# A change to a kernel

A Trainium2 kernel in raw Bass. Each change is traced through the code before it is run; then its result is given, and at the end why.

## The inputs

The reference program's inputs, by name, type and shape:

~~~text
x: float32 [384, 1024]
src: int32 [6528]
dst: int32 [6528]
edge_type_5: int32 [6528]
L0_gnn_edge_type_weights: float32 [4]
L0_gnn_wq: float32 [1024, 1024]
L0_gnn_bq: float32 [1024]
L0_gnn_wk: float32 [1024, 1024]
L0_gnn_bk: float32 [1024]
L0_gnn_wv: float32 [1024, 1024]
L0_gnn_bv: float32 [1024]
L0_gnn_wiq: float32 [1024, 1024]
L0_gnn_biq: float32 [1024]
L0_gnn_wik: float32 [1024, 1024]
L0_gnn_bik: float32 [1024]
L0_gnn_wiv: float32 [1024, 1024]
L0_gnn_biv: float32 [1024]
L0_gnn_wo: float32 [1024, 1024]
L0_gnn_bo: float32 [1024]
~~~

## The kernel

This version passes the check below. Parts that the changes do not touch are left out, as marked.

~~~python
from contextlib import ExitStack
import numpy as np
import concourse.bass as bass
from concourse import mybir
F32 = mybir.dt.float32
F32R = mybir.dt.float32r
F16 = mybir.dt.float16
BF16 = mybir.dt.bfloat16
I32 = mybir.dt.int32
ALU = mybir.AluOpType
ACT = mybir.ActivationFunctionType
P = 128
N = 384
F = 1024
H = 16
D = F // H
NT = N // P
KT = F // P
PAIRS = H // 2
E = 6528
ET = E // P
EG = 4
GROUPS = -(-ET // EG)
DST_ROW = 64
NW = 3 + 3 + 1
SLABS = NW * KT
HALF = 512
GS = F // HALF
KS = KT // GS
RAW = 3
RING = 4
AHEAD = RING - 1
EPS = 1e-5
LOW = -3.0e38
SCALE = 1.0 / float(np.sqrt(D))
UNWRITTEN = -1.0
assert SCALE == 0.125 and H * D == F and ET * P == E
V0, VV0, Q0, K0, QK0, O0 = 0, KT, 2 * KT, 3 * KT, 4 * KT, 6 * KT
BQ, BK, BV, BIQ, BIK, BIV = (n * KT for n in range(6))
WARM = [18, 4, 3]
TILES_AHEAD = 3
UNITS_FROM = 2
CHAIN = (NT + ET) // 2
LATE = CHAIN - NT
UNIT_ORDER = [6, 0, 7, 1, 8, 2, 9, 3, 10, 4, 11, 5, 12]
assert 2 * CHAIN == NT + ET and LATE == 6 * EG and sorted(UNIT_ORDER) == list(range(GROUPS))
LO_ALL = QK0 + TILES_AHEAD + 3
def tiles_of(group):
    return range(group * EG, min((group + 1) * EG, ET))
def gat_kernel(nc, slabs, x, edge_cols, edge_rows, edge_weights, biases, bo, out):
    with ExitStack() as ctx:
        def sb(name, shape, dt):
            return ctx.enter_context(nc.sbuf_tensor(name, shape, dt))
        def sem(name):
            return ctx.enter_context(nc.semaphore(name))
# ... lines 56 to 78 left out
        rows_i = sb("rows_i", [ET, 2, P], I32)
        rows = sb("rows", [ET, 2, P], F32)
        key_row = sb("key_row", [ET, P], F32)
        key = sb("key", [P, ET], F32)
# ... lines 83 to 94 left out
        above = sb("above", [P, P], F16)
        ident = sb("ident", [P, P], F32)
        ew = sb("ew", [P, 4], F32)
        sp = sb("sp", [P, 5, 4], F32)
# ... lines 99 to 111 left out
        head_out = work2[:, NT * N:(NT + 1) * N]
        probs = [[prob[:, 0], prob[:, 1]],
                 [prob[:, 2], work2[:, 0:NT * N].rearrange("p (t n) -> p t n", n=N)]]
        mask_late = prob[:, 1]
        mask_part = prob[:, 0]
        cells = [nc.dram_tensor(f"cells{c}", (N * N + P, 1), F32) for c in range(2)]
        key_rows = nc.dram_tensor("key_rows", (1, E), F32)
        def key_copy(pos):
            first, n = [(work2, 0), (work2, 4), (work2, 8), (work, 0), (work, 4), (work, 8), (prob, 19), (prob, 23),
                        (prob, 3), (prob, 7), (prob, 11), (prob, 15), (prob, 0)][pos], len(tiles_of(UNIT_ORDER[pos])) * P
            flat = prob[:, :, :, :].rearrange("p a t n -> p (a t n)") if first[0] is prob else first[0]
            return flat[:, first[1] * P:first[1] * P + n]
        def cell_rows(c):
            return cells[c][0:N * N, :].rearrange("(t p n) a -> p t (n a)", p=P, n=N)
        banks = ctx.enter_context(nc.psum_tensor("banks", [P, 8, HALF], F32))
        bank = [banks[:, i, :] for i in range(8)]
        h_bank = [bank[4], bank[7], bank[3], bank[5], bank[0], bank[1], bank[2], bank[4]]
        tile_bank = bank[6:8]
        v2_bank = [bank[3:6], bank[0:3]]
        pair_bank = bank[6]
        head_bank = bank[7]
        cut = HALF + HALF // 2
        out_pieces = [(0, n, slice(0, HALF), bank[b][:, :]) for n, b in enumerate((6, 3, 4))]
        out_pieces += [(1, n, slice(HALF, F), bank[b][:, :]) for n, b in enumerate((5, 0))]
        out_pieces += [(1, 2, slice(HALF, cut), bank[1][:, 0:cut - HALF]), (1, 2, slice(cut, F), bank[2][:, 0:F - cut])]
        edges_in, rows_in, small_in, y_in = sem("edges_in"), sem("rows_in"), sem("small_in"), sem("y_in")
        ew_in = sem("ew_in")
        x_in = [[sem(f"x_in{t}_{b}") for b in range(2)] for t in range(NT)]
        slab_in = [sem(f"slab_in{r}") for r in range(RAW)]
        const_step, iota_ok, above_ok = sem("const_step"), sem("iota_ok"), sem("above_ok")
        dump_ok, ident_ok, fill_ok = sem("dump_ok"), sem("ident_ok"), sem("fill_ok")
        edge_step, rows_ok, key_row_ok, keys_out, later_ok, value_ok = (
            sem("edge_step"), sem("rows_ok"), sem("key_row_ok"), sem("keys_out"), sem("later_ok"), sem("value_ok"))
        keys_in = [sem(f"keys_in{i}") for i in range(GROUPS)]
        value_step, live_ok, cell_ok = sem("value_step"), sem("live_ok"), sem("cell_ok")
        filled = sem("filled")
        scattered = [sem(f"scattered{c}") for c in range(2)]
        mask_in = sem("mask_in")
        sp_step, sp_in, sp_exp, sp_ln, sp_ok = sem("sp_step"), sem("sp_in"), sem("sp_exp"), sem("sp_ln"), sem("sp_ok")
        mask_step, mask_ok = sem("mask_step"), sem("mask_ok")
        stats_step, stats_agg, var_ok, rstd_ok, shift_ok, h_ok = (
            sem("stats_step"), sem("stats_agg"), sem("var_ok"), sem("rstd_ok"), sem("shift_ok"), sem("h_ok"))
        h_step, h_last_ok = sem("h_step"), sem("h_last_ok")
        h_turned, h_hi, h_lo = sem("h_turned"), sem("h_hi"), sem("h_lo")
        half_hi, half_lo, early_hi = sem("half_hi"), sem("half_lo"), sem("early_hi")
        slab_hi, slab_lo, slab_lo_dve, slab_used = sem("slab_hi"), sem("slab_lo"), sem("slab_lo_dve"), sem("slab_used")
        tile_hi, tile_lo = sem("tile_hi"), sem("tile_lo")
        v2_done, v2_hi, v2_lo = sem("v2_done"), sem("v2_hi"), sem("v2_lo")
        score_done, masked = sem("score_done"), sem("masked")
        exp_done, inv_ok, prob_ok = sem("exp_done"), sem("inv_ok"), sem("prob_ok")
        pt_done, pt_done_high = sem("pt_done"), sem("pt_done_high")
        pt_hi_ok, pt_lo_ok = sem("pt_hi_ok"), sem("pt_lo_ok")
        head_done, half_ok, head_sum, head_hi, head_lo = (
            sem("head_done"), sem("half_ok"), sem("head_sum"), sem("head_hi"), sem("head_lo"))
        y_ok, out_done, out_ok, stored = sem("y_ok"), sem("out_done"), sem("out_ok"), sem("stored")
        def score_bank(c):
            return bank[c]
        def in_halves(h):
            return h < H - 4
        def pt_place(h, m):
            if not in_halves(h):
                return bank[m][:, 0:N]
            own = slice(h % 2 * NT * D, (h % 2 + 1) * NT * D)
            return banks[:, 2 * m:2 * m + 2, own].rearrange("p x (n d) -> p x n d", d=D)
        def pt_as_placed(pt, h, m):
            return pt[:, m, :].rearrange("p (n x d) -> p x n d", x=2, d=D) if in_halves(h) else pt[:, m, :]
        block = ctx.enter_context(nc.Block())
        def tile_place(t):
            stage, j = t // KT, t % KT
            if stage < 3:
                hi, lo, b = [(b_hi, b_lo, BV), (b_hi, b_lo, BQ), (c_hi, c_lo, BK)][stage]
                return hi[:, j, :], lo[:, j, :], b + j, tile_bank[t % 2]
            pair = (t - 3 * KT) // 2
            hi, lo, b = [(q2_hi, q2_lo, BIQ), (k2_hi, k2_lo, BIK)][t % 2]
            return hi[:, pair % 2, :], lo[:, pair % 2, :], b + pair, bank[7] if t - 3 * KT in (1, 3) else pair_bank
        def split_place(s):
            j = s - O0 - KS
            if j < 0:
                return w_hi[:, s % RING, :], w_lo[:, s % RING, :]
            hi, lo = (b_hi, b_lo) if j < 3 else (c_hi, c_lo)
            part = slice(j % 3 * F, (j % 3 + 1) * F)
            return tuple(a[:, :, :].rearrange("p k n -> p (k n)")[:, part] for a in (hi, lo))
        def wait_split_place(eng, s):
            if s >= O0 + KS:
                eng.wait_ge(slab_used, O0)
            elif s >= RING:
                eng.wait_ge(slab_used, s - RING + 1)
        def lo_by_vector(s):
            return 2 <= s < LO_ALL
        def lo_count(s):
            return sum(lo_by_vector(r) == lo_by_vector(s) for r in range(s + 1))
        def wait_lo(eng, s):
            eng.wait_ge(slab_lo_dve if lo_by_vector(s) else slab_lo, lo_count(s))
        def slabs_of_step(j):
            return [range(38 + 2 * j, 39 + 2 * j), range(39 + 2 * j, 40 + 2 * j)] if j < PAIRS - 2 else [
                range(50 + 3 * (j - 6), 51 + 3 * (j - 6)), range(51 + 3 * (j - 6), 53 + 3 * (j - 6))]
        def chunk_at(j, n, x):
            return 6 * j + 2 * n + x
        def slab_of(t):
            return t if t < KT else t + KT
        def rows_of(h):
            own = (h % 2) * D
            return slice(own, own + D), slice(D - own, 2 * D - own)
        assert [s for j in range(PAIRS) for part in slabs_of_step(j) for s in part] == list(
            range(QK0 + TILES_AHEAD + AHEAD, SLABS))
        @block.sync
        def _(sp_eng):
            for t in range(NT):
                sp_eng.dma_start(x_sb[:, t, 0:HALF], x[t * P:(t + 1) * P, 0:HALF]).then_inc(x_in[t][0], 16)
            def load_keys(pos):
                unit = UNIT_ORDER[pos]
                part = key_rows[0:1, unit * EG * P:(unit * EG + len(tiles_of(unit))) * P]
                sp_eng.dma_start(key_copy(pos), part.to_broadcast([P, len(tiles_of(unit)) * P])).then_inc(
                    keys_in[pos], 16)
            for s in range(SLABS):
# ... lines 227 to 253 left out
                if s == Q0 + 2:
# ... lines 255 to 258 left out
                    sp_eng.dma_start(bo_sb, bo.rearrange("(a n) -> a n", a=1).to_broadcast([P, F])).then_inc(y_in, 16)
            for i, (_, n, cols_out, _) in enumerate(out_pieces):
                sp_eng.wait_ge(out_ok, i + 1)
                sp_eng.dma_start(out[n * P:(n + 1) * P, cols_out], y[:, n, cols_out]).then_inc(stored, 16)
            sp_eng.wait_ge(stored, 16 * len(out_pieces))
        @block.gpsimd
        def _(pool):
            nc.gpsimd.iota(iota[:], pattern=[[1, N]], base=0, channel_multiplier=0,
                           allow_small_or_imprecise_dtypes=True).then_inc(iota_ok, 1)
            nc.gpsimd.memset(above[:], 1.0).then_inc(const_step, 1)
            nc.gpsimd.memset(ident[:], 0.0).then_inc(const_step, 1)
            nc.gpsimd.memset(minus_half[:], -0.5).then_inc(const_step, 1)
            nc.gpsimd.iota(dump[:], pattern=[[0, ET]], base=N * N, channel_multiplier=1,
# ... lines 272 to 276 left out
            nc.gpsimd.affine_select(out=above[:], in_=above[:], compare_op=ALU.is_gt, fill=0.0,
                                    base=0, pattern=[[1, P]], channel_multiplier=-1).then_inc(above_ok, 1)
            nc.gpsimd.affine_select(out=ident[:], in_=ident[:], compare_op=ALU.not_equal, fill=1.0,
                                    base=0, pattern=[[-1, P]], channel_multiplier=1).then_inc(ident_ok, 1)
            for c in range(2):
# ... lines 282 to 286 left out
            def split_lo(s):
                pool.wait_ge(slab_hi, s)
                hi, lo = split_place(s)
                nc.gpsimd.tensor_tensor(lo, raw[:, s % RAW, :], hi.bitcast(F32), ALU.subtract).then_inc(slab_lo, 1)
            def pair_lo_part(pair):
                pool.wait_ge(head_hi, pair + 1)
                nc.gpsimd.tensor_tensor(a_lo[:, pair, :], head_out, a_hi[:, pair, :].bitcast(F32),
                                        ALU.subtract).then_inc(head_lo, 1)
# ... lines 295 to 318 left out
            pool.wait_ge(rows_in, 32)
            nc.gpsimd.tensor_copy(rows[:], rows_i[:]).then_inc(rows_ok, 1)
            pool.wait_ge(rows_ok, 1)
            nc.gpsimd.tensor_scalar(key_row[:], rows[:, 0, :], float(N), 0.0, ALU.mult, ALU.add).then_inc(rows_ok, 1)
            pool.wait_ge(rows_ok, 2)
            nc.gpsimd.tensor_tensor(key_row[:], key_row[:], rows[:, 1, :], ALU.add).then_inc(key_row_ok, 1)
            done = 0
            while done < 2 * CHAIN:
                scatter(done // 2, done % 2)
                done += 1
            for c in range(2):
                pool.wait_ge(scattered[c], 16 * CHAIN)
                pool.dma_start((mask, mask_late)[c], cell_rows(c)).then_inc(mask_in, 16)
            def norm_part(j, n):
                for x in range(2):
                    c = 2 * n + x
                    pool.wait_ge(inv_ok, chunk_at(j, n, x) + 1)
                    nc.gpsimd.tensor_scalar(probs[j % 2][x][:, n, :], probs[j % 2][x][:, n, :],
                                            row_inv[:, j % 2, c:c + 1], 1.0, ALU.mult, ALU.mult).then_inc(prob_ok, 1)
            for j in range(PAIRS):
                first, second = slabs_of_step(j)
                norm_part(j, 0)
                norm_part(j, 1)
                if j >= 2:
                    pair_lo_part(j - 2)
                for s in first:
                    split_lo(s)
                norm_part(j, 2)
# ... lines 347 to 349 left out
        def _(act):
            def split_hi(s):
                act.wait_ge(slab_in[s % RAW], 16 * (s // RAW + 1))
                wait_split_place(act, s)
                nc.scalar.activation(split_place(s)[0], raw[:, s % RAW, :], ACT.Copy).then_inc(slab_hi, 1)
            def tile_hi_part(t):
                hi, _, b, psum = tile_place(t)
                act.wait_ge(slab_used, slab_of(t) + 1)
                nc.scalar.activation(hi, psum[:, 0:N], ACT.Identity, bias=bias[:, b:b + 1]).then_inc(tile_hi, 1)
            def first_slab_hi():
                half = slice(0, HALF)
                act.wait_ge(slab_in[0], 16)
                nc.scalar.activation(w_hi[:, 0, half], raw[:, 0, half], ACT.Copy).then_inc(half_hi, 1)
            for t in range(NT):
                act.dma_start(x_sb[:, t, HALF:F], x[t * P:(t + 1) * P, HALF:F]).then_inc(x_in[t][1], 16)
            for t in range(NT):
                if t == NT - 1:
                    first_slab_hi()
                if t < NT - 1:
                    act.wait_ge(shift_ok, t + 1)
                    nc.scalar.activation(x_sb[:, t, :], x_sb[:, t, :], ACT.Relu, scale=rstd[:, t:t + 1],
                                         bias=shift[:, t:t + 1]).then_inc(h_ok, 1)
                else:
                    act.wait_ge(h_step, 1)
                    act.wait_ge(rstd_ok, NT)
                    for part in (slice(0, HALF // 2), slice(HALF // 2, HALF)):
                        nc.scalar.activation(x_sb[:, t, part], x_sb[:, t, part], ACT.Copy,
                                             scale=rstd[:, t:t + 1]).then_inc(h_ok, 1)
            for k in range(KT):
                act.wait_ge(h_turned, k + 1)
                nc.scalar.activation(a_hi[:, k, :], h_bank[k][:, 0:N], ACT.Copy).then_inc(h_hi, 1)
                if k == KT // 2:
                    split_hi(1)
            for s in range(2, AHEAD):
                split_hi(s)
            act.wait_ge(sp_in, 1)
            nc.scalar.activation(sp[:, 2, :], sp[:, 1, :], ACT.Exp).then_inc(sp_exp, 1)
            act.wait_ge(small_in, 16)
            for s in range(QK0 + TILES_AHEAD):
                if s < 2:
                    tile_hi_part(s)
                split_hi(s + AHEAD)
                if s < VV0:
                    if s >= 2:
                        tile_hi_part(s)
                    if s == 0:
                        act.wait_ge(sp_exp, 1)
                        nc.scalar.activation(sp[:, 3, :], sp[:, 2, :], ACT.Ln, bias=1.0).then_inc(sp_ln, 1)
                    if s == 2:
                        act.wait_ge(sp_ln, 1)
                        nc.scalar.activation(sp[:, 2, 0:3], minus_half[:], ACT.Exp).then_inc(sp_exp, 1)
                elif s < Q0:
                    g, k = (s - VV0) // KS, (s - VV0) % KS
                    if k == KS - 1:
                        for t in range(NT):
                            if t < NT - 1:
                                act.wait_ge(v2_done, g * (NT - 1) + t + 1)
                            else:
                                act.wait_ge(slab_used, s + 1)
                            pairs = PAIRS // GS
                            nc.scalar.activation(
                                v2[:, t, g * pairs:(g + 1) * pairs, 0:4:3, :],
                                v2_bank[g][t][:, :].rearrange("p (a b d) -> p a b d", b=2, d=D),
                                ACT.Copy).then_inc(v2_hi, 1)
                else:
                    tile_hi_part(s - KT)
            def pair_hi_part(pair):
                act.wait_ge(head_sum, 2 * pair + 2)
                nc.scalar.activation(a_hi[:, pair, :], head_out, ACT.Copy).then_inc(head_hi, 1)
            def exp_part(j, n):
                for x in range(2):
                    c = 2 * n + x
                    act.wait_ge(masked, chunk_at(j, n, x) + 1)
                    nc.scalar.activation(probs[j % 2][x][:, n, :], probs[j % 2][x][:, n, :], ACT.Exp, scale=-1.0,
                                         bias=neg_max[:, j % 2, c:c + 1],
                                         accum_out=row_sum[:, j % 2, c:c + 1]).then_inc(exp_done, 1)
            def pt_hi_part(h, m):
                if in_halves(h):
                    both = h // 2 * 2 * NT + 2 * (m + 1)
                    act.wait_ge(pt_done, both)
                    act.wait_ge(pt_done_high, both)
                    if h % 2 == 1:
                        act.wait_ge(head_done, h)
                else:
                    act.wait_ge(pt_done, h * NT + m + 1)
                nc.scalar.activation(pt_as_placed(pt_hi, h, m), pt_place(h, m), ACT.Copy).then_inc(pt_hi_ok, 1)
            def half_part(h):
                own, other = rows_of(h)
                act.wait_ge(head_done, h + 1)
                b = BIV + h // 2
                nc.scalar.activation(half_sum[own, :], head_bank[other, 0:N], ACT.Identity,
                                     bias=bias[own, b:b + 1]).then_inc(half_ok, 1)
            for j in range(PAIRS + 1):
                first, second = slabs_of_step(j) if j < PAIRS else ((), ())
                h = 2 * (j - 1)
                if j >= 2:
                    half_part(h - 1)
                if j < PAIRS:
                    exp_part(j, 0)
                    exp_part(j, 1)
                if j >= 1:
                    for m in range(NT):
                        pt_hi_part(h, m)
                if j >= 2:
                    pair_hi_part(j - 2)
                for s in first:
                    split_hi(s)
                if j < PAIRS - 1:
                    tile_hi_part(3 * KT + 3 + 2 * j)
                if j >= 1:
                    half_part(h)
                if j < PAIRS:
# ... lines 462 to 472 left out
        def _(dve):
            def edge_keys():
                dve.wait_ge(edges_in, 16)
                nc.vector.tensor_copy(cols[:], cols_i[:, 0:2, :]).then_inc(edge_step, 1)
                nc.vector.tensor_scalar(type3[:], cols_i[:, 2, :], 3, None, ALU.add).then_inc(edge_step, 1)
                dve.wait_ge(edge_step, 2)
                nc.vector.scalar_tensor_tensor(key[:], cols[:, 0, :], float(N), cols[:, 1, :],
                                               op0=ALU.mult, op1=ALU.add).then_inc(edge_step, 1)
                nc.vector.tensor_scalar(cls_e[:], type3[:], 3, None, ALU.bitwise_and).then_inc(edge_step, 1)
                dve.wait_ge(dump_ok, 1)
                dve.wait_ge(edge_step, 4)
                nc.vector.tensor_tensor(key_dump[:], key[:], dump[:], ALU.subtract).then_inc(edge_step, 1)
            def edge_sign():
                dve.wait_ge(ew_in, 16)
                nc.vector.tensor_scalar(sp[:, 0, :], ew[:], -1.0, None, ALU.mult).then_inc(sp_step, 1)
                nc.vector.tensor_scalar(sp[:, 4, :], ew[:], 0.0, None, ALU.max).then_inc(sp_step, 1)
                dve.wait_ge(sp_step, 1)
                nc.vector.tensor_tensor(sp[:, 1, :], sp[:, 0, :], ew[:], ALU.min).then_inc(sp_in, 1)
            def shift_part(t):
                dve.wait_ge(rstd_ok, t + 1)
                nc.vector.scalar_tensor_tensor(shift[:, t:t + 1], mean_var[:, t, 0:1], -1.0, rstd[:, t:t + 1],
                                               op0=ALU.mult, op1=ALU.mult).then_inc(shift_ok, 1)
            def edge_unit_later(pos):
                tiles = tiles_of(UNIT_ORDER[pos])
                dve.wait_ge(keys_in[pos], 16)
                dve.wait_ge(above_ok, 1)
                for i, t in enumerate(tiles):
                    turn = pos * EG + i
                    if turn >= 2:
                        dve.wait_ge(later_ok, turn - 1)
                    nc.vector.scalar_tensor_tensor(
                        junk[:, turn % 2, :], key_copy(pos)[:, i * P:(i + 1) * P], key[:, t:t + 1], above[:],
                        op0=ALU.is_equal, op1=ALU.mult, accum_out=later[:, t:t + 1]).then_inc(later_ok, 1)
            def edge_unit_cells(pos):
                tiles = tiles_of(UNIT_ORDER[pos])
                a, b = tiles[0], tiles[-1] + 1
                dve.wait_ge(later_ok, min(pos * EG + EG, ET))
                nc.vector.scalar_tensor_tensor(live[:, a:b], later[:, a:b], 0.0, key_dump[:, a:b],
                                               op0=ALU.is_equal, op1=ALU.mult).then_inc(live_ok, 1)
                dve.wait_ge(live_ok, pos + 1)
                nc.vector.tensor_tensor(cell[:, a:b], live[:, a:b], dump[:, a:b], ALU.add).then_inc(cell_ok, 1)
            def edge_unit(pos):
                edge_unit_later(pos)
                edge_unit_cells(pos)
            def edge_values():
# ... lines 518 to 525 left out
                for c in range(1, 4):
                    last, into = value_part[:, (c - 1) % 2, :], value if c == 3 else value_part[:, c % 2, :]
                    dve.wait_ge(value_step, 2 * c - 1)
                    nc.vector.tensor_scalar(live[:], cls_e[:], float(c), sp[:, 1, c:c + 1], ALU.is_equal,
                                            ALU.mult).then_inc(value_step, 1)
                    dve.wait_ge(value_step, 2 * c)
                    nc.vector.tensor_tensor(into[:, :], live[:], last, ALU.add).then_inc(
                        value_step if c < 3 else value_ok, 1)
                dve.wait_ge(value_ok, 1)
            for t in range(NT):
                for b in range(2):
                    dve.wait_ge(x_in[t][b], 16)
                    nc.vector.bn_stats(stats[:, t, b, :], x_sb[:, t, b * HALF:(b + 1) * HALF]).then_inc(stats_step, 1)
                    if t >= 1 and b == 0:
                        shift_part(t - 1)
                dve.wait_ge(stats_step, 2 * (t + 1))
# ... lines 542 to 553 left out
            def tile_lo_part(t):
                hi, lo, b, psum = tile_place(t)
                dve.wait_ge(tile_hi, t + 1)
                nc.vector.scalar_tensor_tensor(lo, psum[:, 0:N], bias[:, b:b + 1], hi.bitcast(F32),
                                               op0=ALU.add, op1=ALU.subtract).then_inc(tile_lo, 1)
            def pair_lo_part(pair):
                dve.wait_ge(head_hi, pair + 1)
                nc.vector.tensor_tensor(a_lo[:, pair, :], head_out, a_hi[:, pair, :].bitcast(F32),
                                        ALU.subtract).then_inc(head_lo, 1)
            def split_lo(s):
                dve.wait_ge(slab_hi, s)
                hi, lo = split_place(s)
                nc.vector.tensor_tensor(lo, raw[:, s % RAW, :], hi.bitcast(F32), ALU.subtract).then_inc(slab_lo_dve, 1)
            def build_mask():
                dve.wait_ge(mask_in, 32)
                nc.vector.scalar_tensor_tensor(mask_part, mask_late, 0.0, mask, op0=ALU.is_lt,
                                               op1=ALU.mult).then_inc(mask_step, 1)
                dve.wait_ge(mask_step, 1)
                nc.vector.scalar_tensor_tensor(mask, mask_late, 0.0, mask_part, op0=ALU.max,
                                               op1=ALU.add).then_inc(mask_ok, 1)
# ... lines 574 to 580 left out
            for s in range(QK0 + TILES_AHEAD):
# ... lines 582 to 593 left out
                elif s < Q0:
# ... lines 595 to 597 left out
                    if k == KS - 1:
                        for t in range(NT):
                            dve.wait_ge(v2_hi, g * NT + t + 1)
                            pairs = slice(g * PAIRS // GS, (g + 1) * PAIRS // GS)
                            nc.vector.tensor_tensor(
                                v2[:, t, pairs, 1:3, :], v2_bank[g][t][:, :].rearrange("p (a b d) -> p a b d", b=2, d=D),
                                v2[:, t, pairs, 0:4:3, :].bitcast(F32), ALU.subtract).then_inc(v2_lo, 1)
                else:
                    tile_lo_part(s - KT)
                    if s == QK0:
                        build_mask()
            def max_part(j, n):
                for x in range(2):
                    c, at = 2 * n + x, chunk_at(j, n, x)
                    dve.wait_ge(score_done, at + 1)
                    if at == 0:
                        dve.wait_ge(mask_ok, 1)
                    if at == 6:
                        dve.wait_ge(y_ok, NT)
                    nc.vector.tensor_tensor_reduce(
                        out=probs[j % 2][x][:, n, :], in0=score_bank(c)[:, 0:N], in1=mask[:, n, :], scale=-SCALE,
                        scalar=3.4e38, op0=ALU.add, op1=ALU.min,
                        accum_out=neg_max[:, j % 2, c:c + 1]).then_inc(masked, 1)
            def inv_part(j, n):
                for x in range(2):
                    c = 2 * n + x
                    dve.wait_ge(exp_done, chunk_at(j, n, x) + 1)
                    nc.vector.reciprocal(row_inv[:, j % 2, c:c + 1], row_sum[:, j % 2, c:c + 1]).then_inc(inv_ok, 1)
            def pt_lo_part(h, m):
                dve.wait_ge(pt_hi_ok, h * NT + m + 1)
                nc.vector.tensor_tensor(pt_as_placed(pt_lo, h, m), pt_place(h, m),
                                        pt_as_placed(pt_hi, h, m).bitcast(F32), ALU.subtract).then_inc(pt_lo_ok, 1)
            def head_part(h):
                own, _ = rows_of(h)
                dve.wait_ge(half_ok, h + 1)
                if h >= 2:
                    dve.wait_ge(head_lo, h // 2)
                nc.vector.tensor_tensor(head_out[own, :], head_bank[own, 0:N], half_sum[own, :],
                                        ALU.add).then_inc(head_sum, 1)
            def y_part(t):
                dve.wait_ge(y_in, 16 * (NT + 1))
                nc.vector.tensor_tensor(y[:, t, :], y[:, t, :], bo_sb, ALU.add).then_inc(y_ok, 1)
            for j in range(PAIRS + 1):
                h = 2 * (j - 1)
                if j < PAIRS:
                    for n in range(NT):
                        max_part(j, n)
                if j == 0:
                    y_part(0)
                if j >= 2:
                    head_part(h - 1)
                if j < PAIRS:
                    inv_part(j, 0)
                if j == 0:
                    y_part(1)
                if j < PAIRS:
                    inv_part(j, 1)
# ... lines 655 to 674 left out
            dve.wait_ge(y_ok, NT)
            for i, (_, n, cols_out, psum) in enumerate(out_pieces):
                dve.wait_ge(out_done, i + 1)
                nc.vector.tensor_tensor(y[:, n, cols_out], psum, y[:, n, cols_out], ALU.add).then_inc(out_ok, 1)
        @block.tensor
        def _(pe):
            def products(psum, w, a, first, last):
                nc.tensor.matmul(psum, w[0], a[0], start=first, stop=False)
                nc.tensor.matmul(psum, w[1], a[0], start=False, stop=False)
                return nc.tensor.matmul(psum, w[0], a[1], start=False, stop=last)
            def split_slab(s):
                wait_lo(pe, s)
                return split_place(s)
            def tile(t, a_h, a_l, ks=range(KT)):
                hi, lo = split_slab(slab_of(t))
                if t > 3 * KT + 4:
                    pe.wait_ge(tile_lo, t)
                elif t >= 2:
                    pe.wait_ge(tile_lo, t - 1)
                psum = tile_place(t)[3]
                for k in ks:
                    c = slice(k * P, (k + 1) * P)
                    mm = products(psum[:, 0:N], (hi[:, c], lo[:, c]), (a_h[:, k, :], a_l[:, k, :]), k == 0,
                                  k == KT - 1)
                if k == KT - 1:
                    mm.then_inc(slab_used, 1)
            def moving(s, base, a_h, a_l, banks, done):
                hi, lo = split_slab(s)
                g, part = (s - base) // KS, (s - base) % KS
                for n in range(NT):
                    m = slice(n * P, (n + 1) * P)
                    for b in range(GS):
                        k, c = part * GS + b, slice(b * HALF, (b + 1) * HALF)
                        mm = products(banks[g][n][:, :], (a_h[:, k, m], a_l[:, k, m]), (hi[:, c], lo[:, c]),
                                      k == 0, k == KT - 1)
                    if n == NT - 1:
                        mm.then_inc(slab_used, 1)
                    elif part == KS - 1:
                        mm.then_inc(done, 1)
            def warm(n):
                for _ in range(n):
                    nc.tensor.matmul(tile_bank[0][:, 0:N], above[:], iota[:], start=True, stop=True)
            def turn_h(k, t):
                mm = nc.tensor.transpose(h_bank[k][:, t * P:(t + 1) * P], x_sb[:, t, k * P:(k + 1) * P], ident[:])
                if t == NT - 1:
                    mm.then_inc(h_turned, 1)
            pe.wait_ge(iota_ok, 1)
            pe.wait_ge(above_ok, 1)
            warm(WARM[0])
            pe.wait_ge(ident_ok, 1)
            for t in range(NT - 1):
                pe.wait_ge(h_ok, t + 1)
                for k in range(KT - 1):
                    turn_h(k, t)
                warm(WARM[t + 1])
            for b in range(2):
                pe.wait_ge(h_ok, NT + b)
                for k in range(2 * b, 2 * b + 2):
                    turn_h(k, NT - 1)
            def first_tile():
                hi, lo = split_place(0)
                psum = tile_place(0)[3]
                pe.wait_ge(half_lo, 1)
                for k in range(KT):
                    c = slice(k * P, (k + 1) * P)
                    if k == KT // 2:
                        wait_lo(pe, 0)
                    pe.wait_ge(h_hi, k + 1)
                    nc.tensor.matmul(psum[:, 0:N], hi[:, c], a_hi[:, k, :], start=(k == 0), stop=False)
                    nc.tensor.matmul(psum[:, 0:N], lo[:, c], a_hi[:, k, :], start=False, stop=False)
                    if k == 0:
                        pe.wait_ge(h_last_ok, 1)
                        for late in range(KT // 2, KT - 1):
                            turn_h(late, NT - 1)
                    pe.wait_ge(h_lo, k + 1)
                    mm = nc.tensor.matmul(psum[:, 0:N], hi[:, c], a_lo[:, k, :], start=False, stop=(k == KT - 1))
                    if k == 0:
                        for t in range(NT):
                            turn_h(KT - 1, t)
                mm.then_inc(slab_used, 1)
            first_tile()
            for t in range(KT):
                if t >= 1:
                    tile(t, a_hi, a_lo)
            for s in range(VV0, Q0):
                if s - VV0 < KS:
                    pe.wait_ge(tile_lo, (s - VV0 + 1) * GS)
                moving(s, VV0, b_hi, b_lo, v2_bank, v2_done)
            for t in range(KT, 3 * KT):
                tile(t, a_hi, a_lo)
            def pair_tile(t, ks=range(KT)):
                if t % 2 == 0:
                    tile(t, b_hi, b_lo, ks)
                else:
                    tile(t, c_hi, c_lo, ks)
            def scores(j, n):
                turn, m = j % 2, slice(n * P, (n + 1) * P)
                if n == 0:
                    pe.wait_ge(tile_lo, 3 * KT + 2 * j + 2)
                    if j >= 1:
                        pe.wait_ge(masked, chunk_at(j - 1, NT - 1, 1) + 1)
                for p, (q, k) in enumerate(((q2_hi, k2_hi), (q2_hi, k2_lo), (q2_lo, k2_hi))):
                    for x in range(2):
                        own, _ = rows_of(x)
                        mm = nc.tensor.matmul(score_bank(2 * n + x)[:, 0:N], q[own, turn, m], k[own, turn, :],
                                              start=(p == 0), stop=(p == 2))
                        if p == 2:
                            mm.then_inc(score_done, 1)
            def turn_pair(pair):
                pe.wait_ge(prob_ok, chunk_at(pair, NT - 1, 1) + 1)
                for m in range(NT):
                    pe.wait_ge(masked, chunk_at(pair + 1, m, 1) + 1)
                    for x in range(2):
                        for n in range(NT):
                            for high in range(2):
                                own = slice(high * D, (high + 1) * D)
                                at = (x * NT + n) * D
                                mm = nc.tensor.transpose(score_bank(2 * m + high)[:, at:at + D],
                                                         probs[pair % 2][x][own, n, m * P:(m + 1) * P], ident[own, own])
                                if n == NT - 1:
                                    mm.then_inc((pt_done, pt_done_high)[high], 1)
            def turn_probs(h):
                pe.wait_ge(prob_ok, chunk_at(h // 2, NT - 1, h % 2) + 1)
                j = h // 2 + 1
                for m in range(NT):
                    if j < PAIRS:
                        pe.wait_ge(masked, chunk_at(j, m // 2, m % 2) + 1)
                    for n in range(NT):
                        mm = nc.tensor.transpose(pt_place(h, m)[:, n * P:(n + 1) * P],
                                                 probs[h // 2 % 2][h % 2][:, n, m * P:(m + 1) * P], ident[:])
                    mm.then_inc(pt_done, 1)
            def heads_values(h):
                pair = h // 2
                if h >= 1:
                    pe.wait_ge(head_sum, h)
                else:
                    pe.wait_ge(tile_lo, 3 * KT + 4)
                for m in range(NT):
                    pe.wait_ge(pt_lo_ok, h * NT + m + 1)
                    w = v2[:, m, pair, 2 * (h % 2):2 * (h % 2) + 2, :]
                    nc.tensor.matmul(head_bank[:, 0:N], w, pt_hi[:, m, :], start=(m == 0), stop=False)
                    mm = nc.tensor.matmul(head_bank[:, 0:N], w, pt_lo[:, m, :], start=False, stop=(m == NT - 1))
                mm.then_inc(head_done, 1)
            def out_part(piece, ks):
                g, n, cols_out, psum = out_pieces[piece]
                m = slice(n * P, (n + 1) * P)
                for k in ks:
                    s, b = O0 + g * KS + k // GS, k % GS
                    pe.wait_ge(head_lo, k + 1)
                    hi, lo = split_slab(s)
                    start = b * HALF - g * HALF
                    c = slice(cols_out.start + start, cols_out.stop + start)
                    mm = products(psum, (a_hi[:, k, m], a_lo[:, k, m]), (hi[:, c], lo[:, c]),
                                  k == 0, k == KT - 1)
                if k == KT - 1:
                    mm.then_inc(out_done, 1)
            pe.wait_ge(v2_lo, GS * NT)
            for t in range(TILES_AHEAD):
                pair_tile(3 * KT + t)
            def filler(j, at):
                if j < PAIRS - 1 and at < 2:
                    pair_tile(3 * KT + 3 + 2 * j, (range(0, 3), range(3, KT))[at])
                elif j < PAIRS - 2:
                    pair_tile(3 * KT + 4 + 2 * j)
                elif j == PAIRS - 2:
                    pe.wait_ge(tile_lo, 5 * KT)
                    out_part(0, range(0, 4))
                elif j == PAIRS - 1 and at == 0:
                    out_part(0, range(4, 5))
                elif j == PAIRS - 1 and at == 1:
                    pe.wait_ge(masked, chunk_at(j, 1, 1) + 1)
                    out_part(1, range(0, 5))
                elif j == PAIRS - 1:
                    for n in range(2):
                        out_part(n, range(5, 6))
                    pe.wait_ge(masked, chunk_at(j, 2, 0) + 1)
                    out_part(2, range(0, 2))
                elif at == 0:
                    out_part(2, range(2, 4))
                elif at == 1:
                    out_part(2, range(4, 6))
                    pe.wait_ge(masked, chunk_at(PAIRS - 1, 2, 1) + 1)
                    out_part(3, range(0, 2))
                else:
                    out_part(3, range(2, 6))
            for j in range(PAIRS + 1):
                h = 2 * (j - 1)
                if j < PAIRS:
                    for n in range(NT):
                        scores(j, n)
                filler(j, 0)
                if j >= 1 and in_halves(h):
                    turn_pair(j - 1)
                elif j >= 1:
                    turn_probs(h)
                filler(j, 1)
                if j >= 1:
                    heads_values(h)
                    if not in_halves(h + 1):
                        turn_probs(h + 1)
                filler(j, 2)
                if j >= 1:
                    heads_values(h + 1)
            early = range(NT + 1)
            for piece in early:
                out_part(piece, [KT - 2])
            out_part(NT + 1, range(0, 2))
            for piece in early:
                out_part(piece, [KT - 1])
            out_part(NT + 1, range(2, KT))
            out_part(NT + 2, range(0, KT))
            out_part(NT + 3, range(0, KT))
def kernel(x, src, dst, edge_type_5, L0_gnn_edge_type_weights, L0_gnn_wq, L0_gnn_bq, L0_gnn_wk, L0_gnn_bk,
           L0_gnn_wv, L0_gnn_bv, L0_gnn_wiq, L0_gnn_biq, L0_gnn_wik, L0_gnn_bik, L0_gnn_wiv, L0_gnn_biv,
           L0_gnn_wo, L0_gnn_bo):
    import concourse.bacc as bacc
    from concourse.bass_utils import run_bass_kernel_spmd
    def stay(w):
        return np.asarray(w).reshape(KT, P, KT, P).transpose(0, 3, 2, 1).reshape(KT, P, F)
    def move(w):
        return np.asarray(w).reshape(GS, HALF, KS, GS, P).transpose(0, 2, 4, 3, 1).reshape(KT, P, F)
    second = np.stack([stay(L0_gnn_wiq), stay(L0_gnn_wik)], axis=1).reshape(2 * KT, P, F)
    slabs = np.concatenate([stay(L0_gnn_wv), move(L0_gnn_wiv), stay(L0_gnn_wq), stay(L0_gnn_wk), second,
                            move(L0_gnn_wo)])
    edges = [np.asarray(a).reshape(ET, P) for a in (src, dst, edge_type_5)]
    rows = np.zeros((P, P), edges[0].dtype)
    rows[0:ET], rows[DST_ROW:DST_ROW + ET] = edges[0], edges[1]
    biases = np.concatenate([np.asarray(b).reshape(KT, P) for b in (
        L0_gnn_bq, L0_gnn_bk, L0_gnn_bv, L0_gnn_biq, L0_gnn_bik, L0_gnn_biv)]).T
    arrays = {
        "in_slabs": slabs, "in_x": np.asarray(x), "in_edge_cols": np.stack(edges).transpose(2, 0, 1),
        "in_edge_rows": rows, "in_edge_weights": np.asarray(L0_gnn_edge_type_weights), "in_biases": biases,
        "in_bo": np.asarray(L0_gnn_bo),
    }
    arrays = {name: np.ascontiguousarray(a) for name, a in arrays.items()}
    nc = bacc.Bacc("TRN2", target_bir_lowering=False, num_devices=1)
    args = [nc.dram_tensor(name, a.shape, mybir.dt.from_np(a.dtype), kind="ExternalInput").ap()
            for name, a in arrays.items()]
    out = nc.dram_tensor("out_y", (N, F), F32, kind="ExternalOutput").ap()
    gat_kernel(nc, *args, out)
    return run_bass_kernel_spmd(nc, [arrays], core_ids=[0]).results[0]["out_y"]
~~~

## The check

Each version is built for the chip and then run in the instruction-level simulator with its race detector on. The run must end, and the outputs must be finite and agree with the reference within bounds. A version can fail by a data race, a semaphore race, a deadlock, NaN or inf, wrong values, a read of memory that it has not written, or a refusal by the build. The simulator fills memory that was never written with NaN and refuses most reads of bytes that still belong to an earlier tile.

## Change 1, to the kernel above

~~~diff
--- before.py
+++ after.py
@@ -159,22 +159,31 @@
         v2_done, v2_hi, v2_lo = sem("v2_done"), sem("v2_hi"), sem("v2_lo")
         score_done, masked = sem("score_done"), sem("masked")
         exp_done, inv_ok, prob_ok = sem("exp_done"), sem("inv_ok"), sem("prob_ok")
-        pt_done, pt_done_high = sem("pt_done"), sem("pt_done_high")
+        pt_done = sem("pt_done")
+        quarter_done = [sem(f"quarter_done{i}") for i in range(4)]
+        half_done = [sem(f"half_done{i}") for i in range(2)]
         pt_hi_ok, pt_lo_ok = sem("pt_hi_ok"), sem("pt_lo_ok")
         head_done, half_ok, head_sum, head_hi, head_lo = (
             sem("head_done"), sem("half_ok"), sem("head_sum"), sem("head_hi"), sem("head_lo"))
         y_ok, out_done, out_ok, stored = sem("y_ok"), sem("out_done"), sem("out_ok"), sem("stored")
         def score_bank(c):
             return bank[c]
-        def in_halves(h):
+        Q = P // 4
+        def in_parts(h):
             return h < H - 4
+        def quarters(h, m):
+            return h % 2 * NT + m < 2 * NT - 1
         def pt_place(h, m):
-            if not in_halves(h):
+            if not in_parts(h):
                 return bank[m][:, 0:N]
-            own = slice(h % 2 * NT * D, (h % 2 + 1) * NT * D)
-            return banks[:, 2 * m:2 * m + 2, own].rearrange("p x (n d) -> p x n d", d=D)
+            at = h % 2 * NT + m
+            if quarters(h, m):
+                return banks[:, 0:4, at * NT * Q:(at + 1) * NT * Q].rearrange("p r (n d) -> p r n d", d=Q)
+            return banks[:, 4:6, 0:NT * D].rearrange("p r (n d) -> p r n d", d=D)
         def pt_as_placed(pt, h, m):
-            return pt[:, m, :].rearrange("p (n x d) -> p x n d", x=2, d=D) if in_halves(h) else pt[:, m, :]
+            if not in_parts(h):
+                return pt[:, m, :]
+            return pt[:, m, :].rearrange("p (n r d) -> p r n d", n=NT, r=4 if quarters(h, m) else 2)
         block = ctx.enter_context(nc.Block())
         def tile_place(t):
             stage, j = t // KT, t % KT
@@ -424,14 +433,13 @@
                                          bias=neg_max[:, j % 2, c:c + 1],
                                          accum_out=row_sum[:, j % 2, c:c + 1]).then_inc(exp_done, 1)
             def pt_hi_part(h, m):
-                if in_halves(h):
-                    both = h // 2 * 2 * NT + 2 * (m + 1)
-                    act.wait_ge(pt_done, both)
-                    act.wait_ge(pt_done_high, both)
+                if in_parts(h):
+                    for part in quarter_done if quarters(h, m) else half_done:
+                        act.wait_ge(part, h // 2 + 1)
                     if h % 2 == 1:
                         act.wait_ge(head_done, h)
                 else:
-                    act.wait_ge(pt_done, h * NT + m + 1)
+                    act.wait_ge(pt_done, (h - H + 4) * NT + m + 1)
                 nc.scalar.activation(pt_as_placed(pt_hi, h, m), pt_place(h, m), ACT.Copy).then_inc(pt_hi_ok, 1)
             def half_part(h):
                 own, other = rows_of(h)
@@ -782,17 +790,21 @@
                             mm.then_inc(score_done, 1)
             def turn_pair(pair):
                 pe.wait_ge(prob_ok, chunk_at(pair, NT - 1, 1) + 1)
-                for m in range(NT):
-                    pe.wait_ge(masked, chunk_at(pair + 1, m, 1) + 1)
-                    for x in range(2):
-                        for n in range(NT):
-                            for high in range(2):
-                                own = slice(high * D, (high + 1) * D)
-                                at = (x * NT + n) * D
-                                mm = nc.tensor.transpose(score_bank(2 * m + high)[:, at:at + D],
-                                                         probs[pair % 2][x][own, n, m * P:(m + 1) * P], ident[own, own])
-                                if n == NT - 1:
-                                    mm.then_inc((pt_done, pt_done_high)[high], 1)
+                pe.wait_ge(masked, chunk_at(pair + 1, 1, 1) + 1)
+                for x, m in ((x, m) for x in range(2) for m in range(NT)):
+                    if quarters(x, m):
+                        rows, first, done = Q, 0, quarter_done
+                    else:
+                        rows, first, done = D, 4, half_done
+                        pe.wait_ge(masked, chunk_at(pair + 1, 2, 1) + 1)
+                    for n in range(NT):
+                        for i, part in enumerate(done):
+                            own = slice(i * rows, (i + 1) * rows)
+                            at = (x * NT + m) * NT * Q if rows == Q else 0
+                            mm = nc.tensor.transpose(bank[first + i][:, at + n * rows:at + (n + 1) * rows],
+                                                     probs[pair % 2][x][own, n, m * P:(m + 1) * P], ident[own, own])
+                            if n == NT - 1 and (x, m) in ((1, NT - 2), (1, NT - 1)):
+                                mm.then_inc(part, 1)
             def turn_probs(h):
                 pe.wait_ge(prob_ok, chunk_at(h // 2, NT - 1, h % 2) + 1)
                 j = h // 2 + 1
@@ -863,14 +875,14 @@
                     for n in range(NT):
                         scores(j, n)
                 filler(j, 0)
-                if j >= 1 and in_halves(h):
+                if j >= 1 and in_parts(h):
                     turn_pair(j - 1)
                 elif j >= 1:
                     turn_probs(h)
                 filler(j, 1)
                 if j >= 1:
                     heads_values(h)
-                    if not in_halves(h + 1):
+                    if not in_parts(h + 1):
                         turn_probs(h + 1)
                 filler(j, 2)
                 if j >= 1:
~~~

### Trace

1. Hunks in order.
 - Semaphores: `pt_done_high` goes; `quarter_done` (4) and `half_done` (2) come; `pt_done` stays.
 - Placement: `Q = 32`; `in_halves` becomes `in_parts`, still h < 12; `quarters(h, m)` is new; `pt_place` and `pt_as_placed` move the transposed probabilities to banks 0..3 (quarters) or 4..5 (halves).
 - `pt_hi_part` (ACT): waits on the new semaphores; the `pt_done` threshold is rebased.
 - `turn_pair` (PE): transposes in 32-row pieces, with 64-row pieces for the last (x, m); new `masked` waits.
 - PE main loop: renames only.

2. Names. `pt_done_high` was used in `turn_pair` and `pt_hi_part`, and both are rewritten. `rows` and `first` in `turn_pair` are assigned locally, so the SBUF tensor `rows` is untouched elsewhere. The printed semaphores total roughly 100 after a net gain of 5, against the 256 on the core, of which some are reserved. Closed.

3. Space in a bank. `quarters(x, m)` is `x * 3 + m < 5`. First trip (0,0): at = 0, columns 0..95. Middle (0,2): at = 192, up to 287. Last quarter (1,1): at = 4·96 = 384, up to 479, below 512. (1,2) takes banks 4 and 5, columns 0..191. All pieces fit one bank and do not overlap.

4. Do the values land where they are read? For quarter i and tile n, `bank[i][:, at + 32n : at + 32n + 32]` receives the transpose of `probs[...][32i:32i+32, n, m*P:(m+1)*P]`. `pt_place` gives [128, 4, 3, 32] with r = bank. `pt_as_placed` splits 384 as n=3, r=4, d=32, so r, n, d goes to column 128n + 32r + d, which is the right query row. For (1,2), r=2 gives d=64 and column 128n + 64r + d. `pt_place` reads with h%2 as x, the same index as the writer. The dimension count equals the former [128, 2, 3, 64] form. Values agree.

5. Operand legality. Input [32,128], identity `ident[own, own]` [32,32], output [128,32], all fp32. The diagonal block of `ident` at 32i is an identity. Row starts are 0, 32, 64, 96; "TensorE: Matmul & The Clock Gate" allows row tiles at all four. A builder rule against 96 cannot be seen in the printed lines. Output start partition is 0. Legal as far as stated.

6. Can two row tiles meet in one bank? Quarter i always writes bank i; half i writes bank 4+i. The preceding scores wrote bank 1 from rows 64..127, and quarter 1 writes it from rows 32..63. Between them stands `pe.wait_ge(masked, chunk_at(pair + 1, 1, 1) + 1)`: for pair 0 it is 6+2+1+1 = 10, meaning chunks (1,0) and (1,1) were read by DVE after `score_done`. Banks 0..3 hold n = 0, 1, so all four are covered. Banks 4 and 5 get `chunk_at(pair + 1, 2, 1) + 1` = 12 before the halves. Safe on this side.

7. Completion signals. The increment is at n = 2 for (1,1) on each quarter and (1,2) on each half. Each `quarter_done[i]` rises once per pair, from the last transpose of its own row tile; earlier (0,0)..(1,1) pieces on that row tile precede it, and PE matmuls complete in program order. ACT for h = 0 waits 1, for h = 10 waits 6; pairs 0..5 give six increments. Of the new semaphores, head 5 with m = 2 waits only `half_done` at 3, and it reads only banks 4, 5. No threshold can be met by a wrong source.

8. `pt_done` is now raised only by `turn_probs`. Head 12: (12-16+4)·3+m+1 = m+1; head 15, m=2: 12, and four heads times three gives 12. Counts agree.

9. Reuse of banks and `probs`. `scores(j + 1)` follows `heads_values(h + 1)` on PE, which waits `pt_lo_ok` up to (h+2)·3. That needs every DVE read of banks 0..5 and, through `pt_hi_ok`, every quarter and half. The next `max_part` into the same `probs` half waits on those scores. The `pt_hi` overwrite for odd h still waits `head_done`. Ordered.

10. Deadlock? `turn_pair` needs `masked` up to (j,2,1). DVE does all three `max_part(j, n)` first in the iteration, and `scores(j, n)` precede on PE. ACT's `pt_hi_part` of h waits for quarters issued by PE before `filler(j, 1)`. ACT's first two exp chunks, n = 0 and 1, come before and need only `masked`. Pair j-1's `prob_ok` comes from the previous iteration. The old version also needed (j,2,1) before leaving `turn_pair`. Some ACT and DVE loop lines are left out, but the diff does not alter them. No new cycle appears.

11. Accumulation bits. A transpose with its start flag clears bits of banks 0..5. Scores close with `stop=(p == 2)` earlier. `out_part` first touches bank 3 in `filler(7, 1)` and bank 4 in `filler(7, 2)`, after the last `turn_pair` (j = 6). Pair tiles and heads use banks 6 and 7. No open group is broken.

12. ACT against DVE in one bank? After `pt_hi_part(0, 0)` raises `pt_hi_ok` to 1, DVE may run `pt_lo_part(0, 0)`, reading banks 0..3 columns 0..95. ACT may go on to `pt_hi_part(0, 1)`, reading banks 0..3 columns 96..191; its `quarter_done` waits are already met. Nothing orders the two. Previously m = 0 used banks 0, 1 and m = 1 used banks 2, 3, so this overlap is new. "PSUM — Partial Sum Buffer" counts a ScalarE read with a VectorE read on one bank and quadrant as a collision on silicon. Both accesses are reads of disjoint bytes, so a race detector over bytes sees nothing, whereas a bank-level one that counts reads would. This remains open.

13. PE writes against readers. While PE writes banks 0..3, DVE may be in `max_part(j, 2)` on banks 4, 5. While PE writes banks 4, 5 for the halves, ACT may read banks 0..3. The bank sets are disjoint, so no write meets a reader.

14. Weighing. Layout, counts, bank reuse and progress all close. The riskiest new access is the unsynchronised pair of reads in step 12, real on silicon but without a write, so values in the simulator stay right. If that is reported, the failure is a bank conflict; second is a builder objection to row start 96. For the writes, the `masked` wait and the per-row-tile `quarter_done` signals close the ordering. The forecast leans to a pass, with the bank conflict as the main alternative.

Verdict before the run: it passes the check (chance of passing: 66 in 100).

### Result

The version failed with a data race.

~~~text
PsumBankConflict: PSUM bank conflict (core 0): DVE READ(banks) and the earlier Activation READ(banks) both use PSUM bank 0, partitions 0-31, and nothing orders them: the earlier instruction is Activation instruction #106 and engine DVE is only synchronized with Activation instructions through #104.
Prior Instruction I-974 : ACT Activation wait:S[quarter_done3]>=1 out=[dt.float32r@pt_hi_set+768:[[1152, 128], [32, 4], [128, 3], [1, 32]]] in=[dt.float32@banks_set+192:[[4096, 128], [512, 4], [1, 96]], 0, 1, 0] func=ActivationFunctionType.Copy  update:S[pt_hi_ok]++1
Current Instruction I-1828 : DVE TensorTensor wait:S[pt_hi_ok]>=1 out=[dt.float32r@pt_lo_set:[[1152, 128], [32, 4], [128, 3], [1, 32]]] in=[dt.float32@banks_set:[[4096, 128], [512, 4], [1, 96]], dt.float32@pt_hi_set:[[1152, 128], [32, 4], [128, 3], [1, 32]]] op=AluOpType.subtract  update:S[pt_lo_ok]++1
~~~

## Trying a fix

Step 12 found this. Bank 0 is shared by DVE `pt_lo_part(0, 0)`, waiting only `pt_hi_ok` 1 (Activation #104), and #106, `pt_hi_part(0, 2)` at `banks_set+192`. The DVE wait must cover all of a head's quarter reads; an ACT wait would add a dependency on DVE.

~~~diff
--- before.py
+++ after.py
@@ -633,5 +633,6 @@
                     nc.vector.reciprocal(row_inv[:, j % 2, c:c + 1], row_sum[:, j % 2, c:c + 1]).then_inc(inv_ok, 1)
             def pt_lo_part(h, m):
-                dve.wait_ge(pt_hi_ok, h * NT + m + 1)
+                ready = NT - h % 2 if in_parts(h) and quarters(h, m) else m + 1
+                dve.wait_ge(pt_hi_ok, h * NT + ready)
                 nc.vector.tensor_tensor(pt_as_placed(pt_lo, h, m), pt_place(h, m),
                                         pt_as_placed(pt_hi, h, m).bitcast(F32), ALU.subtract).then_inc(pt_lo_ok, 1)
~~~

Even heads wait for three ACT reads, odd heads for two before touching banks 0..3; the third odd read uses banks 4 and 5. `head_done` already orders one head's DVE reads before the next head's ACT reads. ACT's conversions need no subtraction of their own head, so no cycle is expected. Left-out ACT lines for odd heads, likely contiguous conversions, and a builder objection or a second hidden conflict are the remaining risks. Chance of passing: 84 in 100.

The patched version passed the check.

The run confirms that `NT - h % 2` removes the conflict for quarter pieces, though the patched version was not run on a chip. It cures the fault, giving up the overlap of a head's first DVE subtractions with its later ACT quarter reads. In heads below 12, the forecast's "`head_done` already orders" holds; for even heads `heads_values`, the next `turn_pair` and `quarter_done` give the order too. For odd heads it guessed at left-out ACT lines, and the DVE lines that call `pt_lo_part` are left out too, so that the longer wait closes no cycle rests on the run.

## Why change 1 failed

The rule is that ScalarE and VectorE may not access one PSUM bank and 32-partition quadrant at once, reads against reads included. It comes from "PSUM — Partial Sum Buffer". Before the change, in heads below 12 each `m` owned banks 2m and 2m+1, so the wait for `h * NT + m + 1` was enough within a head.

A chip would be harmed if the reads overlap in time: the page reports error 1004 and wrong data for colliding reads.

The trace in hindsight. Step 12 found the place and stated that "Nothing orders the two". Its pair was `pt_hi_part(0, 1)`; the message names `pt_hi_part(0, 2)`, from the same missing order.

Its sentence that "a race detector over bytes sees nothing", whereas a bank-level one would report it, is true as a conditional, and it left open which kind the check uses. The message shows that the detector works by bank and partitions, reads included, as the cited page's rule does.

The false turn is in step 14, which named the conflict as the riskiest point but leaned to a pass: "values in the simulator stay right" does not clear a run that the race detector can stop. The threshold 1, against three ACT instructions whose `quarter_done` waits for head 0 are all met at 1, showed the missing order before the run.

Step 14's second fault, a builder objection to row start 96, did not occur: the failing version reached the race detector, and the patched version keeps those operands and passed.

Step 13 looks only for writes meeting readers, so it does not contradict step 12. The other counts checked, such as those in steps 3, 7, 8 and 11, hold.

To carry over. When a re-layout makes successive pieces share PSUM banks at different columns, recheck each per-piece wait between two of TensorE, ScalarE and VectorE by bank and quadrant, reads against reads included, even though the bytes are disjoint.
